# A change to a kernel

A Trainium2 kernel in Tile for eight cores. Each change is traced through the code before it is run; then its result is given, and at the end why.

## The inputs

From the reference program:

~~~python
kernel_name = 'mk_flamingo_gated_d1_seqx_r8_f94d82'
~~~

The reference program's inputs, by name, type and shape, before any split over the cores:

~~~text
x: bfloat16 [64, 128, 128]
ctx_1024: bfloat16 [64, 77, 128]
g_xattn: bfloat16 [1]
g_ffn: bfloat16 [1]
L0_xattn_Wk: bfloat16 [128, 128]
L0_xattn_Wq: bfloat16 [128, 128]
L0_xattn_Wv: bfloat16 [128, 128]
L0_ffn_sim_matrix: bfloat16 [128, 16]
L0_ffn_gates: bfloat16 [16]
L0_ffn_q_proj: bfloat16 [16, 128, 128]
L0_ffn_k_proj: bfloat16 [16, 128, 128]
L0_ffn_v_proj: bfloat16 [16, 128, 128]
L0_ffn_o_proj: bfloat16 [16, 128, 128]
~~~

## The kernel

This version passes the check below. Lines that stand in the diff are not repeated here, as marked.

~~~python
import concourse.bass as bass
from concourse import mybir
from contextlib import ExitStack
from concourse.masks import make_identity
from concourse.libnrt import PhysicalAddress, logical_to_physical_core_id
from concourse.replica_groups import get_dma_mask_from_physical
BF = mybir.dt.bfloat16
F32 = mybir.dt.float32
ALU = mybir.AluOpType
ACTF = mybir.ActivationFunctionType
# ... lines 11 to 26 stand in the diff
def kernel(tc, ins, outs):
# ... lines 28 to 33 stand in the diff
        keep = es.enter_context(tc.sbuf_pool(name="keep", bufs=1))
        dr = es.enter_context(tc.tile_pool(name="dram", bufs=1, space=bass.MemoryType.DRAM))
        psm = es.enter_context(tc.psum_pool(name="psm", bufs=5))
# ... lines 37 to 204 stand in the diff
            n = len(bs)
            b0 = bs[0]
            R = range(n)
            psS = small([128, n, CTX], F32, f"psS{p}")
            for i in R:
# ... lines 210 to 322 stand in the diff
            n = len(GROUPS[p])
# ... lines 324 to 341 stand in the diff
            d = state[p]
            n = len(GROUPS[p])
            R = range(n)
            qk = d["qk"]
            psS = small([128, n, 128], F32, f"psS2{p}")
            for i in R:
# ... lines 348 to 393 stand in the diff
            bs = GROUPS[p]
            for arm in tc.SwitchCoreId([ET.Pool, ET.SP], n=128):
                rank = arm.logical % 8
                home = arm.logical - rank
                if rank == 0:
                    if not entry:
                        cc.wait_entry_barrier(synchronizes=[r[:] for r in recv])
                    tot = 0
                    for r in range(1, 8):
# ... lines 403 to 410 stand in the diff
                    dst = PhysicalAddress.from_phys(logical_to_physical_core_id(home, arm.node_id_4), node_id=arm.node_id_4)
                    m = get_dma_mask_from_physical(arm.pa.phys, dst.phys)
                    cc.remote_dma(recv[p][:, rank, :], ob[:].rearrange("t i c -> t (i c)"), remote_sem=cc.sems[p],
                                  pid=dst.pnc, routing_id=dst.rid, dma_engine_mask=m)
            entry.append(p)
        def run(main, *rest):
            for _ in main:
                for g_ in rest:
                    next(g_, None)
        def chain(*gs):
            for g_ in gs:
                for _ in g_:
                    yield
        def drain(*gs):
# ... lines 425 to 437 stand in the diff
        run(chain(qkv(3), oproj(1)), attn(2), F[4], F[4])
        drain(F[4])
        send(0)
        send(1)
        run(chain(qkv(4), oproj(2)), attn(3))
        send(2)
        A4 = attn(4)
        run(oproj(3), A4, A4)
        drain(A4)
        send(3)
        drain(oproj(4))
        send(4)
~~~

## The check

Each version is built for the chip and then run in the instruction-level simulator with its race detector on. The run must end, and the outputs must be finite and agree with the reference within bounds. A version can fail by a data race, a semaphore race, a deadlock, NaN or inf, wrong values, a read of memory that it has not written, or a refusal by the build. The simulator fills memory that was never written with NaN and refuses most reads of bytes that still belong to an earlier tile. Tile gives a tile its slot at its first write; tiles of one tag take their slots in the order in which the code first writes them, while other ready work may be reordered; a deadlock over slots is found when the kernel is built.

## Change 1, to the kernel above

~~~diff
--- before.py
+++ after.py
@@ -11,16 +11,16 @@
 AX = mybir.AxisListType
 ET = mybir.EngineType
 NB = 8
-T = 128
 C = 128
 E = 16
+EP = 8
 CTX = 77
 EPS = 1e-5
 LN2 = 0.6931471805599453
 RS = 1.0 / (128.0 ** 0.5)
 GROUPS = [[0], [1, 2], [3, 4], [5, 6], [7]]
 NG = len(GROUPS)
-WAITS = 8
+VIA_PE = (0, 1)
 def input_shard_spec():
     ax = ("core_a", "core_b", "hbm")
     return {"x": (ax, None, None), "ctx_1024": (ax, None, None)}
@@ -28,6 +28,7 @@
     nc = tc.nc
     out = outs[0]
     x, ctx = ins["x"], ins["ctx_1024"]
+    V_, A_, P_ = nc.vector, nc.scalar, nc.gpsimd
     with ExitStack() as es:
         cp = es.enter_context(tc.sbuf_pool(name="const", bufs=1))
         sb = es.enter_context(tc.sbuf_pool(name="work", bufs=3))
@@ -37,168 +38,99 @@
         pbg = es.enter_context(tc.psum_pool(name="pbg", bufs=1))
         def small(shape, dt, name):
             return psm.tile(shape, dt, name=name, tag="sm")
-        nc.scalar.preload_act_table_set("natural_log_exp_and_others")
-        ident = cp.tile([128, 128], BF, name="ident")
-        make_identity(nc, ident[:])
-        onesf = cp.tile([128, 128], F32, name="onesf")
-        nc.vector.memset(onesf[:], 1.0)
-        lb = cp.tile([128, 1], F32, name="lb")
-        nc.vector.memset(lb[:], 20.0 * LN2)
-        lb12 = cp.tile([128, 1], F32, name="lb12")
-        nc.vector.memset(lb12[:], 12.0 * LN2)
-        xs0 = cp.tile([128, 1, C], BF, name="xs0")
-        xs1 = cp.tile([128, NB - 1, C], BF, name="xs1")
-        cx = cp.tile([CTX, NB, C], BF, name="cx")
-        wq = cp.tile([128, 128], BF, name="wq")
-        wk = cp.tile([128, 128], BF, name="wk")
-        wv = cp.tile([128, 128], BF, name="wv")
-        sim = cp.tile([128, E], BF, name="sim")
-        gts = cp.tile([128, E], BF, name="gts")
-        gx = cp.tile([128, 1], BF, name="gx")
-        gf = cp.tile([128, 1], BF, name="gf")
-        wts = {n: [cp.tile([128, E // 2, 128], BF, name=f"W{n}{i}") for i in range(2)] for n in "qkvo"}
+        def const(shape, dt, name):
+            return cp.tile(shape, dt, name=name)
+        recv = [keep.tile([128, 8, len(gr) * C], BF, name=f"recv{p}") for p, gr in enumerate(GROUPS)]
+        cc = es.enter_context(tc.collective(replica_groups=[list(range(8))], shared_outs=[r[:] for r in recv], sems=NG))
+        xs0 = const([128, 1, C], BF, "xs0")
+        xs1 = const([128, NB - 1, C], BF, "xs1")
+        cx0 = const([CTX, 1, C], BF, "cx0")
+        cx1 = const([CTX, NB - 1, C], BF, "cx1")
+        wq = const([128, 128], BF, "wq")
+        wk = const([128, 128], BF, "wk")
+        wv = const([128, 128], BF, "wv")
+        sim = const([64, 2, E], BF, "sim")
+        gts = const([128, E], BF, "gts")
+        gx = const([128, 1], BF, "gx")
+        gf = const([128, 1], BF, "gf")
+        wts = {n: [const([128, EP // 2, 2, 128], BF, f"W{n}{i}") for i in range(2)] for n in "qkvo"}
         def xs(b):
             return xs0[:, 0, :] if b == 0 else xs1[:, b - 1, :]
-        xr = x.rearrange("b t c -> t b c")
-        nc.sync.dma_start(out=xs0[:], in_=xr[:, 0:1, :])
-        nc.scalar.dma_start(out=wk[:], in_=ins["L0_xattn_Wk"][:, :])
-        nc.sync.dma_start(out=cx[:], in_=ctx.rearrange("b p c -> p b c"))
-        nc.scalar.dma_start(out=wq[:], in_=ins["L0_xattn_Wq"][:, :])
-        nc.sync.dma_start(out=wv[:], in_=ins["L0_xattn_Wv"][:, :])
-        nc.gpsimd.dma_start(out=gx[:], in_=ins["g_xattn"][:].partition_broadcast(128))
-        nc.gpsimd.dma_start(out=sim[:], in_=ins["L0_ffn_sim_matrix"][:, :])
-        nc.gpsimd.dma_start(out=gts[:], in_=ins["L0_ffn_gates"][:].partition_broadcast(128))
-        nc.gpsimd.dma_start(out=gf[:], in_=ins["g_ffn"][:].partition_broadcast(128))
-        nc.sync.dma_start(out=xs1[:], in_=xr[:, 1:NB, :])
-        for i in range(2):
-            for n_ in "qkv":
-                nc.sync.dma_start(out=wts[n_][i][:], in_=ins[f"L0_ffn_{n_}_proj"][i * 8:i * 8 + 8, :, :].rearrange("e c h -> c e h"))
-        for i in range(2):
-            nc.sync.dma_start(out=wts["o"][i][:], in_=ins["L0_ffn_o_proj"][i * 8:i * 8 + 8, :, :].rearrange("e c h -> c e h"))
-        def wt(n_, e):
-            return wts[n_][e // 8][:, e % 8, :]
-        Sel = cp.tile([128, 4, 128], BF, name="Sel")
-        nc.gpsimd.memset(Sel[:], 0.0)
-        for g_ in range(4):
-            s_ = Sel[32 * g_:32 * g_ + 32]
-            nc.gpsimd.affine_select(out=s_, in_=s_, compare_op=ALU.not_equal, fill=1.0, base=-4 * g_,
-                                    pattern=[[-1, 4], [0, 128]], channel_multiplier=1)
-        recv = [keep.tile([128, 8, len(gr) * C], BF, name=f"recv{p}") for p, gr in enumerate(GROUPS)]
-        cc = es.enter_context(tc.collective(replica_groups=[list(range(8))], shared_outs=[r[:] for r in recv], sems=NG))
-        mv1 = cp.tile([128, NB, 2], F32, name="mv1")
-        rs1 = cp.tile([128, NB], F32, name="rs1")
+        def cx(b):
+            return cx0[:, 0, :] if b == 0 else cx1[:, b - 1, :]
+        def wt(n_, ep, j):
+            return wts[n_][ep // 4][:, ep % 4, j, :]
+        ident = const([128, 128], BF, "ident")
+        ones = const([64, 64], F32, "ones")
+        lb = const([128, 1], F32, "lb")
+        lb12 = const([128, 1], F32, "lb12")
+        Sel = const([128, 2, 2, 64], BF, "Sel")
+        mv1 = const([128, NB, 2], F32, "mv1")
+        rs1 = const([128, NB], F32, "rs1")
         xc = [keep.tile([128, C], F32, name=f"xc{b}") for b in range(NB)]
-        def stats1(lo, hi, eng):
+        rq = const([128, 6], F32, "rq")
+        rqm = const([128, 2], F32, "rqm")
+        wqc = const([128, 128], BF, "wqc")
+        AT = const([128, 128], BF, "AT")
+        vm6 = const([128, 6], F32, "vm6")
+        vm = const([128, 2], F32, "vm")
+        wvE = const([128, C + 1], BF, "wvE")
+        sn = const([64, 2, E], BF, "sn")
+        sg = const([128, E], F32, "sg")
+        sq = const([64, 2, E], F32, "sq")
+        rn = const([64, E], F32, "rn")
+        tgx = const([128, 1], F32, "tgx")
+        tgf = const([128, 1], F32, "tgf")
+        xT, cT, G, V = {}, {}, {}, {}
+        def stats1(lo, hi):
             for b in range(lo, hi):
                 st = sb.tile([128, 6], F32, name=f"st1_{b}", tag="st1")
-                nc.vector.bn_stats(out=st[:], in_=xs(b))
-                nc.vector.bn_aggr(out=mv1[:, b, :], in_=st[:])
-                nc.gpsimd.tensor_scalar(out=xc[b][:], in0=xs(b), scalar1=mv1[:, b, 0:1], scalar2=None, op0=ALU.subtract)
+                V_.bn_stats(out=st[:], in_=xs(b))
+                V_.bn_aggr(out=mv1[:, b, :], in_=st[:])
+                P_.tensor_scalar(out=xc[b][:], in0=xs(b), scalar1=mv1[:, b, 0:1], scalar2=None, op0=ALU.subtract)
+        def scale1(lo, hi):
             r = rs1[:, lo:hi]
-            nc.vector.tensor_scalar(out=r, in0=mv1[:, lo:hi, 1], scalar1=EPS, scalar2=128.0, op0=ALU.add, op1=ALU.mult)
-            nc.scalar.activation(out=r, in_=r, func=ACTF.Ln)
-            nc.scalar.activation(out=r, in_=r, func=ACTF.Exp, scale=-0.5)
-        xT = {}
-        def transpose_x(bs, name):
+            V_.tensor_scalar(out=r, in0=mv1[:, lo:hi, 1], scalar1=EPS, scalar2=128.0, op0=ALU.add, op1=ALU.mult)
+            A_.activation(out=r, in_=r, func=ACTF.Ln)
+            A_.activation(out=r, in_=r, func=ACTF.Exp, scale=-0.5)
+        def tr_x(bs, name):
             ps = small([128, len(bs), 128], BF, "psX" + name)
             for i, b in enumerate(bs):
                 nc.tensor.transpose(out=ps[:, i, :], in_=xs(b), identity=ident[:])
-            t_ = cp.tile([128, len(bs), 128], BF, name="xT" + name)
-            nc.scalar.copy(out=t_[:], in_=ps[:])
+            t_ = const([128, len(bs), 128], BF, "xT" + name)
+            A_.copy(out=t_[:], in_=ps[:])
             for i, b in enumerate(bs):
                 xT[b] = t_[:, i, :]
-        cT, G, V = {}, {}, {}
-        def transpose_ctx(bs, name):
+        def tr_ctx(bs, name):
             ps = small([128, len(bs), CTX + 1], BF, "psC" + name)
             for i, b in enumerate(bs):
-                nc.tensor.transpose(out=ps[:, i, 0:CTX], in_=cx[:, b, :], identity=ident[0:CTX, 0:CTX])
-            t_ = cp.tile([128, len(bs), CTX], BF, name="cT" + name)
-            nc.scalar.copy(out=t_[:], in_=ps[:, :, 0:CTX])
+                nc.tensor.transpose(out=ps[:, i, 0:CTX], in_=cx(b), identity=ident[0:CTX, 0:CTX])
+            t_ = const([128, len(bs), CTX], BF, "cT" + name)
+            A_.copy(out=t_[:], in_=ps[:, :, 0:CTX])
             for i, b in enumerate(bs):
                 cT[b] = t_[:, i, :]
             return t_
-        def keys(t_, bs, name):
-            g = cp.tile([128, len(bs), CTX], BF, name="G" + name)
-            for lo in range(0, len(bs), 4):
-                n = min(4, len(bs) - lo)
-                ps = small([128, n, CTX], F32, f"psG{name}{lo}")
-                nc.tensor.matmul(ps[:], lhsT=AT[:], rhs=t_[:, lo:lo + n, :], start=True, stop=True)
-                nc.scalar.copy(out=g[:, lo:lo + n, :], in_=ps[:])
-            for i, b in enumerate(bs):
-                G[b] = g[:, i, :]
+        def keys(t_, bs, lo, hi, name):
+            n = hi - lo
+            g = const([128, n, CTX], BF, "G" + name)
+            ps = small([128, n, CTX], F32, f"psG{name}")
+            nc.tensor.matmul(ps[:], lhsT=AT[:], rhs=t_[:, lo:hi, :], start=True, stop=True)
+            A_.copy(out=g[:], in_=ps[:])
+            for i in range(n):
+                G[bs[lo + i]] = g[:, i, :]
         def values(bs, name):
             ps = small([CTX, len(bs), C + 1], F32, "psV" + name)
             for i, b in enumerate(bs):
                 nc.tensor.matmul(ps[:, i, :], lhsT=cT[b], rhs=wvE[:], start=True, stop=True)
-            v = cp.tile([CTX, len(bs), C + 1], BF, name="V" + name)
-            nc.scalar.mul(out=v[:], in_=ps[:], mul=tgx[0:CTX, 0:1])
+            v = const([CTX, len(bs), C + 1], BF, "V" + name)
+            A_.mul(out=v[:], in_=ps[:], mul=tgx[0:CTX, 0:1])
             for i, b in enumerate(bs):
                 V[b] = v[:, i, :]
-        stats1(0, 1, None)
-        transpose_x([0], "0")
-        rq = cp.tile([128, 6], F32, name="rq")
-        rqm = cp.tile([128, 2], F32, name="rqm")
-        nc.vector.bn_stats(out=rq[:], in_=wq[:])
-        nc.vector.bn_aggr(out=rqm[:], in_=rq[:])
-        wqc = cp.tile([128, 128], BF, name="wqc")
-        nc.vector.tensor_scalar(out=wqc[:], in0=wq[:], scalar1=rqm[:, 0:1], scalar2=None, op0=ALU.subtract)
-        psA = small([128, 128], F32, "psA")
-        nc.tensor.matmul(psA[:], lhsT=wk[:], rhs=wqc[:], start=True, stop=True)
-        AT = cp.tile([128, 128], BF, name="AT")
-        nc.vector.tensor_copy(out=AT[:], in_=psA[:])
-        t0 = transpose_ctx([0], "0")
-        keys(t0, [0], "0")
-        def tanh(src, name):
-            t_ = cp.tile([128, 1], F32, name=name)
-            nc.scalar.activation(out=t_[:], in_=src[:], func=ACTF.Exp, scale=2.0)
-            nc.vector.tensor_scalar(out=t_[:], in0=t_[:], scalar1=1.0, scalar2=None, op0=ALU.add)
-            nc.vector.reciprocal(out=t_[:], in_=t_[:])
-            nc.vector.tensor_scalar(out=t_[:], in0=t_[:], scalar1=-2.0, scalar2=1.0, op0=ALU.mult, op1=ALU.add)
-            return t_
-        tgx = tanh(gx, "tgx")
-        psW = small([128, 128], BF, "psW")
-        nc.tensor.transpose(out=psW[:], in_=wv[:], identity=ident[:])
-        vm6 = cp.tile([128, 6], F32, name="vm6")
-        vm = cp.tile([128, 2], F32, name="vm")
-        nc.vector.bn_stats(out=vm6[:], in_=psW[:])
-        nc.vector.bn_aggr(out=vm[:], in_=vm6[:])
-        wvE = cp.tile([128, C + 1], BF, name="wvE")
-        nc.vector.tensor_scalar(out=wvE[:, 0:C], in0=psW[:], scalar1=vm[:, 0:1], scalar2=None, op0=ALU.subtract)
-        nc.vector.tensor_copy(out=wvE[:, C:C + 1], in_=vm[:, 0:1])
-        values([0], "0")
+        def tanh_tail(t_):
+            V_.tensor_scalar(out=t_[:], in0=t_[:], scalar1=1.0, scalar2=None, op0=ALU.add)
+            V_.reciprocal(out=t_[:], in_=t_[:])
+            V_.tensor_scalar(out=t_[:], in0=t_[:], scalar1=-2.0, scalar2=1.0, op0=ALU.mult, op1=ALU.add)
         state = [dict() for _ in range(NG)]
-        def setup_rest():
-            transpose_x(list(range(1, 5)), "1")
-            t1 = transpose_ctx(list(range(1, NB)), "1")
-            stats1(1, NB, None)
-            yield
-            keys(t1, list(range(1, NB)), "1")
-            yield
-            values([1, 2], "1")
-            transpose_x(list(range(5, NB)), "2")
-            yield
-            values([3, 4], "2")
-            yield
-            values([5, 6], "3")
-            values([7], "4")
-            yield
-        sn = cp.tile([128, E], BF, name="sn")
-        sg = cp.tile([128, E], F32, name="sg")
-        tgf = []
-        def setup_router():
-            sq = cp.tile([128, E], F32, name="sq")
-            nc.vector.tensor_tensor(out=sq[:], in0=sim[:], in1=sim[:], op=ALU.mult)
-            psN = small([128, E], F32, "psN")
-            nc.tensor.matmul(psN[:], lhsT=onesf[:], rhs=sq[:], start=True, stop=True)
-            rn = cp.tile([128, E], F32, name="rn")
-            nc.vector.tensor_scalar(out=rn[:], in0=psN[:], scalar1=1e-24, scalar2=None, op0=ALU.max)
-            nc.scalar.activation(out=rn[:], in_=rn[:], func=ACTF.Ln, scale=2.0 ** 24)
-            nc.scalar.activation(out=rn[:], in_=rn[:], func=ACTF.Exp, scale=-0.5, bias=lb12[:, 0:1])
-            nc.vector.scalar_tensor_tensor(out=sn[:], in0=sim[:], scalar=RS, in1=rn[:], op0=ALU.mult, op1=ALU.mult)
-            nc.scalar.activation(out=sg[:], in_=gts[:], func=ACTF.Exp, scale=-1.0)
-            nc.vector.tensor_scalar(out=sg[:], in0=sg[:], scalar1=1.0, scalar2=None, op0=ALU.add)
-            nc.vector.reciprocal(out=sg[:], in_=sg[:])
-            tgf.append(tanh(gf, "tgf"))
         def front(p):
             d = state[p]
             bs = GROUPS[p]
@@ -210,113 +142,136 @@
                 nc.tensor.matmul(psS[:, i, :], lhsT=xT[bs[i]], rhs=G[bs[i]], start=True, stop=True)
             yield
             nb = sb.tile([128, n], F32, name=f"nb{p}", tag="nb")
-            nc.vector.tensor_reduce(out=nb[:], in_=psS[:], axis=AX.X, op=ALU.max, negate=True)
-            nc.vector.tensor_tensor(out=nb[:], in0=nb[:], in1=rs1[:, b0:b0 + n], op=ALU.mult)
+            V_.tensor_reduce(out=nb[:], in_=psS[:], axis=AX.X, op=ALU.max, negate=True)
+            V_.tensor_tensor(out=nb[:], in0=nb[:], in1=rs1[:, b0:b0 + n], op=ALU.mult)
             yield
             P = sb.tile([128, n, CTX], BF, name=f"P{p}", tag="P")
             al = sb.tile([128, n], F32, name=f"al{p}", tag="al")
             for i in R:
-                nc.scalar.activation(out=P[:, i, :], in_=psS[:, i, :], func=ACTF.Exp, scale=rs1[:, b0 + i:b0 + i + 1], bias=nb[:, i:i + 1], accum_out=al[:, i:i + 1])
+                A_.activation(out=P[:, i, :], in_=psS[:, i, :], func=ACTF.Exp, scale=rs1[:, b0 + i:b0 + i + 1], bias=nb[:, i:i + 1], accum_out=al[:, i:i + 1])
             yield
             psP = small([CTX, n, 128], BF, f"psP{p}")
             for i in R:
                 nc.tensor.transpose(out=psP[:, i, :], in_=P[:, i, :], identity=ident[:])
-            nc.vector.reciprocal(out=al[:], in_=al[:])
+            V_.reciprocal(out=al[:], in_=al[:])
             yield
             PT = sb.tile([CTX, n, 128], BF, name=f"PT{p}", tag="PT")
-            nc.scalar.copy(out=PT[:], in_=psP[:])
+            A_.copy(out=PT[:], in_=psP[:])
             yield
             psAt = small([128, n, C + 1], F32, f"psAt{p}")
             for i in R:
                 nc.tensor.matmul(psAt[:, i, :], lhsT=PT[:, i, :], rhs=V[bs[i]], start=True, stop=True)
             yield
             x1c = keep.tile([128, n, C], BF, name=f"x1c{p}")
-            m1 = sb.tile([128, n], F32, name=f"m1_{p}", tag="m1_")
-            for i in R:
-                nc.vector.scalar_tensor_tensor(out=x1c[:, i, :], in0=psAt[:, i, 0:C], scalar=al[:, i:i + 1], in1=xc[bs[i]][:], op0=ALU.mult, op1=ALU.add)
-            yield
-            nc.vector.tensor_tensor(out=m1[:], in0=psAt[:, :, C], in1=al[:], op=ALU.mult)
-            nc.vector.tensor_tensor(out=m1[:], in0=m1[:], in1=mv1[:, b0:b0 + n, 0], op=ALU.add)
-            psH = small([128, n, 128], BF, f"psH{p}")
-            for i in R:
-                nc.tensor.transpose(out=psH[:, i, :], in_=x1c[:, i, :], identity=ident[:])
+            for i in R:
+                V_.scalar_tensor_tensor(out=x1c[:, i, :], in0=psAt[:, i, 0:C], scalar=al[:, i:i + 1], in1=xc[bs[i]][:], op0=ALU.mult, op1=ALU.add)
+            yield
+            psH = small([128, 2, n, 128], BF, f"psH{p}")
+            for i in R:
+                for j in range(2):
+                    for s in range(2):
+                        nc.tensor.transpose(out=psH[64 * s:64 * s + 64, j, i, :], in_=x1c[:, i, :].rearrange("t (r j) -> t j r", j=2)[:, j, :], identity=ident[:], tile_position=(0, 64 * s))
             ssq = sb.tile([128, n], F32, name=f"ssq{p}", tag="ssq")
             junk = sb.tile([128, n, C], BF, name=f"junk{p}", tag="junk")
             for i in R:
-                nc.scalar.activation(out=junk[:, i, :], in_=x1c[:, i, :], func=ACTF.Square, accum_out=ssq[:, i:i + 1])
-            yield
-            hT = sb.tile([128, n, 128], BF, name=f"hT{p}", tag="hT")
-            nc.vector.tensor_copy(out=hT[:], in_=psH[:])
-            yield
-            r2 = sb.tile([128, 2, n], F32, name=f"r2{p}", tag=f"r2{p}")
-            nc.vector.tensor_scalar(out=r2[:, 0, :], in0=ssq[:], scalar1=1.0 / C, scalar2=EPS, op0=ALU.mult, op1=ALU.add)
-            nc.vector.tensor_scalar(out=r2[:, 1, :], in0=ssq[:], scalar1=1.0 / C, scalar2=1e-24 / 128.0 * EPS, op0=ALU.mult, op1=ALU.max)
+                A_.activation(out=junk[:, i, :], in_=x1c[:, i, :], func=ACTF.Square, accum_out=ssq[:, i:i + 1])
+            yield
+            hT = sb.tile([128, 2, n, 128], BF, name=f"hT{p}", tag="hT")
+            V_.tensor_copy(out=hT[:], in_=psH[:])
+            yield
+            r2 = keep.tile([128, 2, n], F32, name=f"r2{p}")
+            V_.tensor_scalar(out=r2[:, 1, :], in0=ssq[:], scalar1=1.0 / C, scalar2=1e-24 / 128.0 * EPS, op0=ALU.mult, op1=ALU.max)
+            V_.tensor_scalar(out=r2[:, 0, :], in0=ssq[:], scalar1=1.0 / C, scalar2=EPS, op0=ALU.mult, op1=ALU.add)
             psL = small([128, n, E], F32, f"psL{p}")
             for i in R:
-                nc.tensor.matmul(psL[:, i, :], lhsT=hT[:, i, :], rhs=sn[:], start=True, stop=True)
-            nc.scalar.activation(out=r2[:], in_=r2[:], func=ACTF.Ln, scale=2.0 ** 40)
-            nc.scalar.activation(out=r2[:], in_=r2[:], func=ACTF.Exp, scale=-0.5, bias=lb[:, 0:1])
+                for j in range(2):
+                    nc.tensor.matmul(psL[:, i, :], lhsT=hT[0:64, j, i, :], rhs=sn[:, j, :], start=j == 0, stop=j == 1)
+            A_.activation(out=r2[:], in_=r2[:], func=ACTF.Ln, scale=2.0 ** 40)
+            A_.activation(out=r2[:], in_=r2[:], func=ACTF.Exp, scale=-0.5, bias=lb[:, 0:1])
             yield
             L = sb.tile([128, n, E], F32, name=f"L{p}", tag="L")
             m8 = sb.tile([128, n, 8], F32, name=f"m8{p}", tag="m8")
             for i in R:
-                nc.vector.scalar_tensor_tensor(out=L[:, i, :], in0=psL[:, i, :], scalar=r2[:, 1, i:i + 1], in1=sg[:], op0=ALU.mult, op1=ALU.subtract)
-            for i in R:
-                nc.vector.max(out=m8[:, i, :], in_=L[:, i, :])
+                V_.scalar_tensor_tensor(out=L[:, i, :], in0=psL[:, i, :], scalar=r2[:, 1, i:i + 1], in1=sg[:], op0=ALU.mult, op1=ALU.subtract)
+            for i in R:
+                V_.max(out=m8[:, i, :], in_=L[:, i, :])
             yield
             mp = sb.tile([128, n], F32, name=f"mp{p}", tag="mp")
-            nc.vector.tensor_scalar(out=mp[:], in0=m8[:, :, 0], scalar1=0.0, scalar2=None, op0=ALU.max)
+            V_.tensor_scalar(out=mp[:], in0=m8[:, :, 0], scalar1=0.0, scalar2=None, op0=ALU.max)
+            ex = sb.tile([128, n, E], F32, name=f"ex{p}", tag="ex")
+            for i in R:
+                V_.tensor_scalar(out=ex[:, i, :], in0=L[:, i, :], scalar1=0.0, scalar2=mp[:, i:i + 1], op0=ALU.max, op1=ALU.subtract)
+            A_.activation(out=ex[:], in_=ex[:], func=ACTF.Exp)
+            c4 = sb.tile([128, n], F32, name=f"c4{p}", tag="c4")
+            V_.tensor_scalar(out=c4[:], in0=m8[:, :, 0], scalar1=0.0, scalar2=4.0, op0=ALU.is_gt, op1=ALU.mult)
             thr = sb.tile([128, n], F32, name=f"th{p}", tag="th")
-            nc.vector.scalar_tensor_tensor(out=thr[:], in0=m8[:, :, 0], scalar=0.0, in1=m8[:, :, 1], op0=ALU.is_gt, op1=ALU.add)
-            ex = sb.tile([128, n, E], F32, name=f"ex{p}", tag="ex")
-            nc.vector.scalar_tensor_tensor(out=ex[:], in0=L[:], scalar=0.0, in1=mp[:].unsqueeze(2).to_broadcast([128, n, E]), op0=ALU.max, op1=ALU.subtract)
-            nc.scalar.activation(out=ex[:], in_=ex[:], func=ACTF.Exp)
-            mk = sb.tile([128, n, E], F32, name=f"mk{p}", tag="mk")
-            nc.vector.tensor_tensor(out=mk[:], in0=L[:], in1=thr[:].unsqueeze(2).to_broadcast([128, n, E]), op=ALU.is_ge)
-            nc.vector.scalar_tensor_tensor(out=mk[:], in0=L[:], scalar=0.0, in1=mk[:], op0=ALU.is_gt, op1=ALU.max)
-            yield
-            nc.vector.tensor_tensor(out=ex[:], in0=ex[:], in1=mk[:], op=ALU.mult)
+            for i in R:
+                V_.tensor_scalar(out=thr[:, i:i + 1], in0=c4[:, i:i + 1], scalar1=m8[:, i, 1:2], scalar2=1e-37, op0=ALU.add, op1=ALU.min)
+            yield
             sw = sb.tile([128, n], F32, name=f"sw{p}", tag="sw")
-            nc.vector.tensor_reduce(out=sw[:], in_=ex[:], axis=AX.X, op=ALU.add)
-            nc.vector.reciprocal(out=sw[:], in_=sw[:])
-            nc.vector.tensor_tensor(out=sw[:], in0=sw[:], in1=r2[:, 0, :], op=ALU.mult)
-            yield
-            W = keep.tile([128, n, E, 128], BF, name=f"W{p}")
-            k = 8 if p == 0 else n
-            wr = sb.tile([128, k, E], BF, name=f"wr{p}", tag=f"wr{min(p, 1)}")
-            nc.vector.tensor_tensor(out=wr[:], in0=ex[:].to_broadcast([128, k, E]), in1=sw[:].unsqueeze(2).to_broadcast([128, k, E]), op=ALU.mult)
-            psT = small([k * E, 128], BF, f"psT{p}")
-            nc.tensor.transpose(out=psT[:], in_=wr[:], identity=ident[:])
-            yield
-            wT = sb.tile([k * E, 128], BF, name=f"wT{p}", tag=f"wT{min(p, 1)}")
-            nc.vector.tensor_copy(out=wT[:], in_=psT[:])
-            yield
-            Z = sb.tile([128, n, E, 128], BF, name=f"Z{p}", tag="Z")
-            x1r = keep.tile([128, n, C], F32, name=f"x1r{p}")
-            d.update(W=W, r2=r2, Z=Z, x1r=x1r)
-            if p == 0:
-                pw = [small([128, 4, 128], F32, f"psB{g_}") for g_ in range(4)]
-                for i in range(4):
+            for i in R:
+                V_.scalar_tensor_tensor(out=ex[:, i, :], in0=L[:, i, :], scalar=thr[:, i:i + 1], in1=ex[:, i, :], op0=ALU.is_ge, op1=ALU.mult, accum_out=sw[:, i:i + 1])
+            V_.reciprocal(out=sw[:], in_=sw[:])
+            yield
+            if p in VIA_PE:
+                wr = sb.tile([128, n, 8, 2, EP], BF, name=f"wr{p}", tag=f"wr{p}")
+            else:
+                wr = sb.tile([128, 2, EP, n], BF, name=f"wr{p}", tag="wr")
+            for i in R:
+                src = ex[:, i, :].rearrange("t (ep s) -> t s ep", s=2)
+                dst = wr[:, :, :, i]
+                if p in VIA_PE:
+                    dst = wr[:, i]
+                    src = src.unsqueeze(1).to_broadcast([128, 8, 2, EP])
+                V_.tensor_scalar(out=dst, in0=src, scalar1=sw[:, i:i + 1], scalar2=r2[:, 0, i:i + 1], op0=ALU.mult, op1=ALU.mult)
+            W = keep.tile([128, EP, n, 128], BF, name=f"W{p}")
+            Z = sb.tile([128, EP, 2, n, 128], BF, name=f"Z{p}", tag="Z")
+            d.update(W=W, r2=r2, Z=Z)
+            def zmul(e0, e1):
+                k = e1 - e0
+                V_.tensor_tensor(out=Z[:, e0:e1].rearrange("q e j b t -> q e j (b t)"),
+                                     in0=W[:, e0:e1].rearrange("q e b t -> q e (b t)").unsqueeze(2).to_broadcast([128, k, 2, n * 128]),
+                                     in1=hT[:].rearrange("q j b t -> q j (b t)").unsqueeze(1).to_broadcast([128, k, 2, n * 128]), op=ALU.mult)
+            if p in VIA_PE:
+                psT = small([128, n, 128], BF, f"psT{p}")
+                for i in R:
+                    nc.tensor.transpose(out=psT[:, i, :], in_=wr[:, i].rearrange("t d s ep -> t (d s ep)"), identity=ident[:])
+                yield
+                wT = sb.tile([128, n, 128], BF, name=f"wT{p}", tag="wTp")
+                V_.tensor_copy(out=wT[:], in_=psT[:])
+                yield
+                pw = [small([128, 2, n, 128], F32, f"psB{p}_{g_}") for g_ in range(4)]
+                for i in range(2):
                     for g_ in range(4):
                         r_ = slice(32 * g_, 32 * g_ + 32)
-                        nc.tensor.matmul(pw[g_][:, i, :], lhsT=Sel[r_, i, :], rhs=wT[r_, :], start=True, stop=True, tile_position=(32 * g_, 0))
+                        nc.tensor.matmul(pw[g_][:, i], lhsT=Sel[r_, i], rhs=wT[r_], start=True, stop=True, tile_position=(32 * g_, 0))
                 yield
                 for g_ in range(4):
-                    nc.scalar.copy(out=W[:, 0, 4 * g_:4 * g_ + 4, :], in_=pw[g_][:])
-                    nc.vector.tensor_tensor(out=Z[:, 0, 4 * g_:4 * g_ + 4, :], in0=W[:, 0, 4 * g_:4 * g_ + 4, :], in1=hT[:, 0, :].unsqueeze(1).to_broadcast([128, 4, 128]), op=ALU.mult)
+                    A_.copy(out=W[:, 2 * g_:2 * g_ + 2], in_=pw[g_][:])
+                    zmul(2 * g_, 2 * g_ + 2)
+                    yield
             else:
+                psT = small([n * E, 128], BF, f"psT{p}")
+                nc.tensor.transpose(out=psT[:], in_=wr[:].rearrange("t s ep b -> t (s ep b)"), identity=ident[:])
+                yield
+                wT = sb.tile([n * E, 128], BF, name=f"wT{p}", tag="wTd")
+                V_.tensor_copy(out=wT[:], in_=psT[:])
                 wd = dr.tile([n * E, 128], BF, name=f"wd{p}")
                 nc.sync.dma_start(out=wd[:], in_=wT[:])
-                nc.sync.dma_start(out=W[:], in_=wd[:].rearrange("(b e) t -> b e t", b=n).partition_broadcast(128))
-                for _ in range(WAITS):
-                    yield
-                for q in range(2):
-                    for i in R:
-                        es_ = slice(q * 8, q * 8 + 8)
-                        nc.vector.tensor_tensor(out=Z[:, i, es_, :], in0=W[:, i, es_, :], in1=hT[:, i, :].unsqueeze(1).to_broadcast([128, 8, 128]), op=ALU.mult)
-                        yield
-            for i in R:
-                nc.gpsimd.tensor_scalar(out=x1r[:, i, :], in0=x1c[:, i, :], scalar1=m1[:, i:i + 1], scalar2=None, op0=ALU.add)
+                for s in range(2):
+                    nc.sync.dma_start(out=W[64 * s:64 * s + 64].rearrange("q e b t -> q (e b t)"),
+                                      in_=wd[8 * n * s:8 * n * (s + 1), :].rearrange("r t -> (r t)").partition_broadcast(64))
+                for _ in range(6):
+                    yield
+                for q in range(0, EP, 2):
+                    zmul(q, q + 2)
+                    yield
+            x1r = keep.tile([128, n, C], F32, name=f"x1r{p}")
+            m1 = sb.tile([128, n], F32, name=f"m1_{p}", tag="m1_")
+            for i in R:
+                V_.scalar_tensor_tensor(out=m1[:, i:i + 1], in0=psAt[:, i, C:C + 1], scalar=al[:, i:i + 1], in1=mv1[:, b0 + i, 0:1], op0=ALU.mult, op1=ALU.add)
+                P_.tensor_scalar(out=x1r[:, i, :], in0=x1c[:, i, :], scalar1=m1[:, i:i + 1], scalar2=None, op0=ALU.add)
+            d.update(x1r=x1r)
             yield
         def qkv(p):
             d = state[p]
@@ -324,18 +279,19 @@
             Z = d["Z"]
             psQK = pbg.tile([128, 2, n, 128], F32, name=f"psQK{p}", tag="qk")
             psV = pbg.tile([128, n, 128], F32, name=f"psVV{p}", tag="v")
-            for e in range(E):
-                f, l = e == 0, e == E - 1
-                nc.tensor.matmul(psQK[:, 0], lhsT=wt("q", e), rhs=Z[:, :, e, :], start=f, stop=l, skip_group_check=True)
-                nc.tensor.matmul(psQK[:, 1], lhsT=wt("k", e), rhs=Z[:, :, e, :], start=False, stop=l, skip_group_check=True)
-                for i in range(n):
-                    nc.tensor.matmul(psV[:, i, :], lhsT=Z[:, i, e, :], rhs=wt("v", e), start=f and i == 0, stop=l, skip_group_check=True)
-                if e % 2 == 1 and not l:
+            for ep in range(EP):
+                for j in range(2):
+                    f, l = ep + j == 0, ep == EP - 1 and j == 1
+                    nc.tensor.matmul(psQK[:, 0], lhsT=wt("q", ep, j), rhs=Z[:, ep, j], start=f, stop=l, skip_group_check=True)
+                    nc.tensor.matmul(psQK[:, 1], lhsT=wt("k", ep, j), rhs=Z[:, ep, j], start=False, stop=l, skip_group_check=True)
+                    for i in range(n):
+                        nc.tensor.matmul(psV[:, i, :], lhsT=Z[:, ep, j, i, :], rhs=wt("v", ep, j), start=f and i == 0, stop=l, skip_group_check=True)
+                if ep < EP - 1:
                     yield
             qk = sb.tile([128, 2, n, 128], BF, name=f"qk{p}", tag="qk")
             v = sb.tile([128, n, 128], BF, name=f"v{p}", tag="vv")
-            nc.scalar.copy(out=qk[:], in_=psQK[:])
-            nc.scalar.copy(out=v[:], in_=psV[:])
+            A_.copy(out=qk[:], in_=psQK[:])
+            V_.tensor_copy(out=v[:], in_=psV[:])
             d.update(qk=qk, v=v)
             yield
         def attn(p):
@@ -348,46 +304,55 @@
                 nc.tensor.matmul(psS[:, i, :], lhsT=qk[:, 0, i, :], rhs=qk[:, 1, i, :], start=True, stop=True)
             yield
             mx = sb.tile([128, n], F32, name=f"mx2{p}", tag="mx2")
-            nc.vector.tensor_reduce(out=mx[:], in_=psS[:], axis=AX.X, op=ALU.max, negate=True)
-            nc.vector.tensor_scalar(out=mx[:], in0=mx[:], scalar1=RS, scalar2=None, op0=ALU.mult)
+            V_.tensor_reduce(out=mx[:], in_=psS[:], axis=AX.X, op=ALU.max, negate=True)
+            V_.tensor_scalar(out=mx[:], in0=mx[:], scalar1=RS, scalar2=None, op0=ALU.mult)
             P = sb.tile([128, n, 128], BF, name=f"P2{p}", tag="P2")
             al2 = sb.tile([128, n], F32, name=f"al2{p}", tag="al2")
             for i in R:
-                nc.scalar.activation(out=P[:, i, :], in_=psS[:, i, :], func=ACTF.Exp, scale=RS, bias=mx[:, i:i + 1], accum_out=al2[:, i:i + 1])
+                A_.activation(out=P[:, i, :], in_=psS[:, i, :], func=ACTF.Exp, scale=RS, bias=mx[:, i:i + 1], accum_out=al2[:, i:i + 1])
             yield
             psP = small([128, n, 128], BF, f"psP2{p}")
             for i in R:
                 nc.tensor.transpose(out=psP[:, i, :], in_=P[:, i, :], identity=ident[:])
             PT = sb.tile([128, n, 128], BF, name=f"PT2{p}", tag="PT2")
-            nc.scalar.copy(out=PT[:], in_=psP[:])
-            yield
-            psO = small([128, n, 128], F32, f"psO{p}")
-            for i in R:
-                nc.tensor.matmul(psO[:, i, :], lhsT=d["v"][:, i, :], rhs=PT[:, i, :], start=True, stop=True)
-            oT = sb.tile([128, n, 128], BF, name=f"oT{p}", tag="oT")
-            nc.scalar.copy(out=oT[:], in_=psO[:])
-            nc.vector.tensor_tensor(out=al2[:], in0=al2[:], in1=d["r2"][:, 0, :], op=ALU.mult)
-            nc.vector.reciprocal(out=al2[:], in_=al2[:])
-            nc.vector.tensor_scalar(out=al2[:], in0=al2[:], scalar1=tgf[0][:, 0:1], scalar2=None, op0=ALU.mult)
-            yield
-            Z2 = sb.tile([128, n, E, 128], BF, name=f"Z2{p}", tag="Z2")
-            for i in R:
-                for q in range(2):
-                    es_ = slice(q * 8, q * 8 + 8)
-                    nc.vector.tensor_tensor(out=Z2[:, i, es_, :], in0=d["W"][:, i, es_, :], in1=oT[:, i, :].unsqueeze(1).to_broadcast([128, 8, 128]), op=ALU.mult)
-                yield
+            A_.copy(out=PT[:], in_=psP[:])
+            yield
+            psO = small([128, 2, n, 128], F32, f"psO{p}")
+            for i in R:
+                for j in range(2):
+                    for s in range(2):
+                        nc.tensor.matmul(psO[64 * s:64 * s + 64, j, i, :], lhsT=d["v"][:, i, :].rearrange("t (r j) -> t j r", j=2)[:, j, :], rhs=PT[:, i, :], start=True, stop=True, tile_position=(0, 64 * s))
+            oT = sb.tile([128, 2, n, 128], BF, name=f"oT{p}", tag="oT")
+            A_.copy(out=oT[:], in_=psO[:])
+            V_.tensor_tensor(out=al2[:], in0=al2[:], in1=d["r2"][:, 0, :], op=ALU.mult)
+            V_.reciprocal(out=al2[:], in_=al2[:])
+            V_.tensor_scalar(out=al2[:], in0=al2[:], scalar1=tgf[:, 0:1], scalar2=None, op0=ALU.mult)
+            yield
+            Z2 = sb.tile([128, EP, 2, n, 128], BF, name=f"Z2{p}", tag="Z2")
             d.update(Z2=Z2, al2=al2)
+            W = d["W"]
+            for e0 in range(0, EP, 2):
+                V_.tensor_tensor(out=Z2[:, e0:e0 + 2].rearrange("q e j b t -> q e j (b t)"),
+                                 in0=W[:, e0:e0 + 2].rearrange("q e b t -> q e (b t)").unsqueeze(2).to_broadcast([128, 2, 2, n * 128]),
+                                 in1=oT[:].rearrange("q j b t -> q j (b t)").unsqueeze(1).to_broadcast([128, 2, 2, n * 128]), op=ALU.mult)
+                if e0 == EP // 2 - 2:
+                    yield
+            yield
         def oproj(p):
             d = state[p]
             n = len(GROUPS[p])
             ob = keep.tile([128, n, C], BF, name=f"ob{p}")
             ps = pbg.tile([128, n, 128], F32, name=f"psOo{p}", tag="o")
+            for ep in range(EP):
+                for j in range(2):
+                    for i in range(n):
+                        nc.tensor.matmul(ps[:, i, :], lhsT=d["Z2"][:, ep, j, i, :], rhs=wt("o", ep, j), start=ep + j + i == 0, stop=ep == EP - 1 and j == 1, skip_group_check=True)
+                if ep % 4 == 3:
+                    yield
             for i in range(n):
-                for e in range(E):
-                    nc.tensor.matmul(ps[:, i, :], lhsT=d["Z2"][:, i, e, :], rhs=wt("o", e), start=e == 0, stop=e == E - 1, skip_group_check=True)
-                nc.vector.scalar_tensor_tensor(out=ob[:, i, :], in0=ps[:, i, :], scalar=d["al2"][:, i:i + 1], in1=d["x1r"][:, i, :], op0=ALU.mult, op1=ALU.add)
-                yield
+                V_.scalar_tensor_tensor(out=ob[:, i, :], in0=ps[:, i, :], scalar=d["al2"][:, i:i + 1], in1=d["x1r"][:, i, :], op0=ALU.mult, op1=ALU.add)
             d.update(ob=ob)
+            yield
         entry = []
         def send(p):
             ob = state[p]["ob"]
@@ -403,8 +368,8 @@
                         m = get_dma_mask_from_physical(
                             logical_to_physical_core_id(home + r, arm.node_id_4), arm.pa.phys)
                         tot += bin(m).count("1")
+                    nc.sync.dma_start(out=out[bs[0]:bs[0] + len(bs), :, :].rearrange("b t c -> t b c"), in_=ob[:])
                     cc.wait_inc(cc.sems[p], tot, acquire=[recv[p][:]])
-                    nc.sync.dma_start(out=out[bs[0]:bs[0] + len(bs), :, :].rearrange("b t c -> t b c"), in_=ob[:])
                     for i, b in enumerate(bs):
                         nc.sync.dma_start(out=out.rearrange("(r b) t c -> b t r c", r=8)[b, :, 1:8, :], in_=recv[p][:, 1:8, i * C:(i + 1) * C])
                 else:
@@ -425,13 +390,139 @@
             for g_ in gs:
                 for _ in g_:
                     pass
-        setup_router()
         F = [front(p) for p in range(NG)]
-        run(F[0], chain(SR := setup_rest(), F[1]))
-        drain(SR)
-        run(qkv(0), F[1], F[1], F[2])
-        drain(F[1])
-        run(qkv(1), attn(0), F[2], F[2], F[3])
+        f0 = lambda: next(F[0], None)
+        f1 = lambda: next(F[1], None)
+        B1 = list(range(1, NB))
+        with tc.manual_schedule(engines={ET.PE, ET.DVE, ET.Activation, ET.Pool, ET.SP}):
+            xr = x.rearrange("b t c -> t b c")
+            cr = ctx.rearrange("b p c -> p b c")
+            nc.sync.dma_start(out=wq[:], in_=ins["L0_xattn_Wq"][:, :])
+            A_.dma_start(out=wk[:], in_=ins["L0_xattn_Wk"][:, :])
+            A_.preload_act_table_set("natural_log_exp_and_others")
+            make_identity(nc, ident[:])
+            P_.dma_start(out=gx[:], in_=ins["g_xattn"][:].partition_broadcast(128))
+            P_.dma_start(out=sim[:], in_=ins["L0_ffn_sim_matrix"].rearrange("(r j) e -> r j e", j=2))
+            P_.dma_start(out=gts[:], in_=ins["L0_ffn_gates"][:].partition_broadcast(128))
+            P_.dma_start(out=gf[:], in_=ins["g_ffn"][:].partition_broadcast(128))
+            nc.sync.dma_start(out=cx0[:], in_=cr[:, 0:1, :])
+            nc.sync.dma_start(out=xs0[:], in_=xr[:, 0:1, :])
+            nc.sync.dma_start(out=wv[:], in_=ins["L0_xattn_Wv"][:, :])
+            nc.sync.dma_start(out=cx1[:], in_=cr[:, 1:NB, :])
+            nc.sync.dma_start(out=xs1[:], in_=xr[:, 1:NB, :])
+            for grp in ((0, "qkv"), (1, "qkv"), (0, "o"), (1, "o")):
+                for n_ in grp[1]:
+                    src = ins[f"L0_ffn_{n_}_proj"].rearrange("e c h -> (e c h)").rearrange("(ep q f) -> q ep f", ep=EP, f=256)
+                    nc.sync.dma_start(out=wts[n_][grp[0]][:].rearrange("q e j h -> q e (j h)"), in_=src[:, grp[0] * 4:grp[0] * 4 + 4, :])
+            V_.memset(ones[:], 1.0)
+            V_.memset(lb[:], 20.0 * LN2)
+            V_.memset(lb12[:], 12.0 * LN2)
+            V_.bn_stats(out=rq[:], in_=wq[:])
+            V_.bn_aggr(out=rqm[:], in_=rq[:])
+            V_.tensor_scalar(out=wqc[:], in0=wq[:], scalar1=rqm[:, 0:1], scalar2=None, op0=ALU.subtract)
+            psA = small([128, 128], F32, "psA")
+            nc.tensor.matmul(psA[:], lhsT=wk[:], rhs=wqc[:], start=True, stop=True)
+            t0 = tr_ctx([0], "0")
+            tr_x([0], "0")
+            V_.tensor_copy(out=AT[:], in_=psA[:])
+            stats1(0, 1)
+            scale1(0, 1)
+            keys(t0, [0], 0, 1, "0")
+            f0()
+            A_.activation(out=tgx[:], in_=gx[:], func=ACTF.Exp, scale=2.0)
+            psW = small([128, 128], BF, "psW")
+            nc.tensor.transpose(out=psW[:], in_=wv[:], identity=ident[:])
+            V_.bn_stats(out=vm6[:], in_=psW[:])
+            V_.bn_aggr(out=vm[:], in_=vm6[:])
+            f0()
+            f0()
+            V_.tensor_scalar(out=wvE[:, 0:C], in0=psW[:], scalar1=vm[:, 0:1], scalar2=None, op0=ALU.subtract)
+            V_.tensor_copy(out=wvE[:, C:C + 1], in_=vm[:, 0:1])
+            tanh_tail(tgx)
+            t1 = tr_ctx(B1, "1")
+            values([0], "0")
+            f0()
+            V_.tensor_tensor(out=sq[:], in0=sim[:], in1=sim[:], op=ALU.mult)
+            stats1(1, 3)
+            f0()
+            f0()
+            tr_x([1, 2], "1")
+            keys(t1, B1, 0, 2, "1")
+            f0()
+            scale1(1, 3)
+            psN = small([64, E], F32, "psN")
+            for j in range(2):
+                nc.tensor.matmul(psN[:], lhsT=ones[:], rhs=sq[:, j, :], start=j == 0, stop=j == 1)
+            V_.tensor_scalar(out=rn[:], in0=psN[:], scalar1=1e-24, scalar2=None, op0=ALU.max)
+            A_.activation(out=rn[:], in_=rn[:], func=ACTF.Ln, scale=2.0 ** 24)
+            A_.activation(out=rn[:], in_=rn[:], func=ACTF.Exp, scale=-0.5, bias=lb12[0:64, 0:1])
+            f0()
+            f0()
+            V_.scalar_tensor_tensor(out=sn[:], in0=sim[:], scalar=RS, in1=rn[:].unsqueeze(1).to_broadcast([64, 2, E]), op0=ALU.mult, op1=ALU.mult)
+            A_.activation(out=sg[:], in_=gts[:], func=ACTF.Exp, scale=-1.0)
+            V_.tensor_scalar(out=sg[:], in0=sg[:], scalar1=1.0, scalar2=None, op0=ALU.add)
+            V_.reciprocal(out=sg[:], in_=sg[:])
+            f0()
+            f1()
+            values([1, 2], "1")
+            P_.memset(Sel[:], 0.0)
+            for g_ in range(4):
+                s_ = Sel[32 * g_:32 * g_ + 32]
+                P_.affine_select(out=s_, in_=s_, compare_op=ALU.not_equal, fill=1.0, base=-2 * g_,
+                                 pattern=[[-1, 2], [-8, 2], [0, 64]], channel_multiplier=1)
+            f0()
+            f1()
+            f0()
+            f1()
+            f0()
+            f0()
+            f1()
+            f0()
+            f1()
+            f0()
+            f1()
+            f0()
+            f1()
+            f0()
+            f0()
+            f0()
+            q0 = qkv(0)
+            next(q0)
+            f1()
+            f1()
+            next(q0)
+            f1()
+            f1()
+            next(q0)
+            f1()
+            f1()
+            next(q0)
+            f1()
+            f1()
+            f1()
+            next(q0)
+            f1()
+            f1()
+            next(q0)
+            f1()
+            f1()
+            f0()
+            next(q0)
+            drain(q0)
+            drain(F[1])
+            drain(F[0])
+            stats1(3, NB)
+            scale1(3, NB)
+            A_.activation(out=tgf[:], in_=gf[:], func=ACTF.Exp, scale=2.0)
+            tanh_tail(tgf)
+        tr_x([3, 4, 5, 6], "2")
+        keys(t1, B1, 2, 4, "2")
+        values([3, 4], "2")
+        keys(t1, B1, 4, 7, "3")
+        tr_x([7], "3")
+        values([5, 6], "3")
+        values([7], "4")
+        run(qkv(1), attn(0), F[2], F[2], F[2], F[3])
         drain(F[2])
         run(chain(qkv(2), oproj(0)), attn(1), F[3], F[3], F[4])
         drain(F[3])
~~~

### Trace

1. The hunks, in order:
   - Constants: `T` and `WAITS` go; `EP = 8` and `VIA_PE = (0, 1)` come.
   - Setup: constant tiles are declared first, and ctx is split into `cx0`/`cx1`. Weights become [128, 4, 2, 128], and `Sel` becomes [128, 2, 2, 64]. The helpers `tr_x`, `keys` and `values` draw from tag "sm".
   - `front`: `psH` and `hT` gain a j axis, and the router mask is rewritten. A PE broadcast path serves p = 0 and 1. `m1` moves to the last segment.
   - `qkv`, `attn`, `oproj`: loops run over ep and j; `psO` is [128, 2, n, 128].
   - `send`: the rank's own output DMA moves ahead of `cc.wait_inc`.
   - Driver: `tc.manual_schedule(engines={ET.PE, ET.DVE, ET.Activation, ET.Pool, ET.SP})` now encloses a hand-written interleaving of `f0`, `f1` and `q0`.

2. PSUM size. `psm` has `bufs=5` under the single tag "sm", and `pbg` has `bufs=1` with tags qk, v and o. That is 5 + 3 = 8 banks, which is all that the Trainium skill's PSUM page gives a partition. With n = 2, `pw` is 2·2·128·4 = 2048 bytes and `psO` is the same; `psC1` is 7·78·2 = 1092. Each fits one bank, so at most five "sm" tiles can be live.

3. Router mask. `c4` is 4 when the top logit is positive, and `thr = min(m8[1] + c4, 1e-37)`. With a positive top, the second is above about -2, so `thr` is 1e-37 and `is_ge` selects the positive logits. Otherwise `thr` is the second value and two experts are kept. This is the old rule; it closes.

4. Broadcast through `Sel`. A row r of a 32-row group is filled where r = 2g + i + 8s. `wr` is laid out as (d, s, ep), so row 8s + ep with ep = 2g + i carries the wanted weight. Output column 64s + q goes to that half of the partitions, and `pw[g_][:, i]` lands in `W[:, 2g + i]`. The indices agree.

5. First writers. `sn`, `sg` and `rn` are written before `f0` reaches segment 10. `G` and `V` for 1 and 2 come from `keys(t1, B1, 0, 2, "1")` and `values([1, 2], "1")`; the first stands before `f1` segment 1, the second before segment 6. `xc1` and `xc2` come from `stats1(1, 3)`. `tgf` is written inside the block, before any `attn`. No missing writer shows.

6. Segments of `front` for p in `VIA_PE`, one per yield:
   - 1 psS, 2 nb, 3 P, 4 psP, 5 PT, 6 psAt, 7 x1c, 8 psH, 9 hT, 10 psL, 11 L.
   - 12 ex and thr, 13 sw, 14 psT, 15 wT, 16 the four `pw` matmul groups.
   - 17 to 20, one `A_.copy` and one `zmul` each; 21 `m1` and `x1r`.

   The last reader of `psAt` is now `V_.scalar_tensor_tensor(out=m1[:, i:i + 1], in0=psAt[:, i, C:C + 1], ...)` in segment 21. So `psAt{p}` keeps its slot from segment 6 to segment 21.

7. Calls before `q0`. `f0` runs 1 after `keys(t0, ...)`, 2 and 3 after `psW`, 4 after `values([0], "0")`, and 5 and 6 after `stats1(1, 3)`. It runs 7 after the second `keys`, 8 and 9 after `rn`, and 10 after `sg`. Then `f1` runs 1, and after `Sel` the order is f0 11, f1 2, f0 12, f1 3, f0 13, f0 14, f1 4, f0 15, f1 5, f0 16, f1 6, f0 17, f1 7, f0 18, 19, 20. So at `q0 = qkv(0)`, `front(0)` has done 20 segments and `front(1)` has done 7. `psAt0` is still unread by its `m1`.

8. Do the first four `pw` tiles already overrun the slots? At f0 segment 16 `psT0` has been copied by segment 15 and `psP1` by f1 segment 5. Live are `psAt0` and four `psB0_*`, exactly 5. `psAt1` (f1 segment 6) then waits on PE for the copy of `psB0_0` in f0 segment 17. That copy is on ACT and needs only matmuls issued on PE before `psAt1`. With each engine following its own order this wait ends, and `psAt1` takes that slot.

9. Calls after `q0`: f1 8, 9; then 10, 11; then 12, 13; then 14, 15, 16; then 17, 18; then 19, 20; and only then `f0()`, which is segment 21. `psH1`, `psL1` and `psT1` come and go through free slots, since their readers stand in the next segments. At f1 segment 16 both `psAt0` and `psAt1` are live: their `m1` reads are in f0 21 and f1 21, both later in the code. Three slots remain and `pw` needs four: demand 6 against 5.

10. Can one `pw` tile finish early and lend its slot? The loop is `for i in range(2): for g_ in range(4):`, so PE first does i = 0 with g = 0, 1, 2, 3 and only then i = 1. `psB1_0`, `psB1_1` and `psB1_2` take the three free slots. `psB1_3` gets its first write before any i = 1 matmul, so none of the first three is complete or copied. The fourth must wait for `psAt0` or `psAt1`.

11. Who releases them?
    - `psAt0` is freed by DVE in f0 segment 21, placed after f1 segments 17 to 20 on DVE.
    - Segment 17 holds `zmul(0, 2)` on DVE, which reads `W[:, 0:2]` written by `A_.copy(out=W[:, 2 * g_:2 * g_ + 2], in_=pw[g_][:])`.
    - That copy needs the i = 1, g = 0 matmul on PE, which stands behind the first write of `psB1_3`, which waits for a slot.

    `psAt1` is worse: it is freed in f1 segment 21, by `drain(F[1])`. The chain PE → DVE → ACT → PE closes on itself.

12. Could the order be loosened? The `m1` of `front(0)` has its data early, and a free scheduler could lift it over the `zmul` calls. But the block is `manual_schedule` over engines that include PE, DVE and Activation, and its interleaving by hand has meaning only if these engines keep the written order. Under that reading the wait cannot end, and Tile finds a slot cycle when the kernel is built.

13. Remaining places. In `send`, the DMA of `ob` only reads, and the wait keeps its total `tot` and its acquire of `recv[p]`; moving the DMA ahead changes no count. In `qkv`, q starts the shared `psQK` bank and k uses `start=False`. The PSUM page says a first-matmul flag clears the whole bank's bits on the quadrants that the matmul writes, here all of them, so k's first write overwrites; this is sound. `m1` has one PSUM tensor input, which that page permits VectorE.

14. Weighing. Arithmetic and first writes close. The slot count at f1 segment 16 does not: two held `psAt` tiles and four `pw` tiles on five buffers, with the release ordered behind the consumers of the waiting tiles. It does not depend on timing and is met at build. The forecast is a slot deadlock; the one reservation is how strictly the manual schedule keeps DVE order.

Verdict before the run: it deadlocks (chance of passing: 6 in 100).

### Result

The version deadlocked.

~~~text
concourse.bass_interp.DeadlockException: Deadlock detected!
Tile psB1_3_479 (needed by I-483, InstMatmult from kernel.py::247) is waiting for a slot of tag 'sm' of pool 'psm' (bufs=5); all of that tag's slots are held by psAt0_266, psAt1_380, psB1_0_476, psB1_1_477, psB1_2_478.
If the tiles on a line above must be live at the same time, raise bufs= for their tag or give some of them another tag.
Core 0, ins I-484, InstMatmult from kernel.py::247 deadlocked waiting for instruction I-483, InstMatmult from kernel.py::247 to start in instruction I-484
Core 0, ins I-485, InstMatmult from kernel.py::247 deadlocked waiting for instruction I-484, InstMatmult from kernel.py::247 to start in instruction I-485
Core 0, ins I-488, InstMatmult from kernel.py::285 deadlocked waiting for instruction I-487, InstMatmult from kernel.py::247 to start in instruction I-488
Core 0, ins I-489, InstMatmult from kernel.py::286 deadlocked waiting for instruction I-488, InstMatmult from kernel.py::285 to start in instruction I-489
Core 0, ins I-490, InstMatmult from kernel.py::288 deadlocked waiting for instruction I-489, InstMatmult from kernel.py::286 to start in instruction I-490
Core 0, ins I-491, InstMatmult from kernel.py::285 deadlocked waiting for instruction I-488, InstMatmult from kernel.py::285 to start in instruction I-491
Core 0, ins I-491, InstMatmult from kernel.py::285 deadlocked waiting for instruction I-490, InstMatmult from kernels/tile_own_2
~~~

## Trying a fix

Steps 9 to 11 found this: psB1_3 finds the five slots held by psAt0, psAt1, psB1_0, psB1_1 and psB1_2. A repair has to read each psAt's column C right after x1c; raising bufs would exceed eight banks. The message is cut at its end.

~~~diff
--- before.py
+++ after.py
@@ -166,4 +166,7 @@
             for i in R:
                 V_.scalar_tensor_tensor(out=x1c[:, i, :], in0=psAt[:, i, 0:C], scalar=al[:, i:i + 1], in1=xc[bs[i]][:], op0=ALU.mult, op1=ALU.add)
+            m1 = sb.tile([128, n], F32, name=f"m1_{p}", tag="m1_")
+            for i in R:
+                V_.scalar_tensor_tensor(out=m1[:, i:i + 1], in0=psAt[:, i, C:C + 1], scalar=al[:, i:i + 1], in1=mv1[:, b0 + i, 0:1], op0=ALU.mult, op1=ALU.add)
             yield
             psH = small([128, 2, n, 128], BF, f"psH{p}")
@@ -268,7 +271,5 @@
                     yield
             x1r = keep.tile([128, n, C], F32, name=f"x1r{p}")
-            m1 = sb.tile([128, n], F32, name=f"m1_{p}", tag="m1_")
-            for i in R:
-                V_.scalar_tensor_tensor(out=m1[:, i:i + 1], in0=psAt[:, i, C:C + 1], scalar=al[:, i:i + 1], in1=mv1[:, b0 + i, 0:1], op0=ALU.mult, op1=ALU.add)
+            for i in R:
                 P_.tensor_scalar(out=x1r[:, i, :], in0=x1c[:, i, :], scalar1=m1[:, i:i + 1], scalar2=None, op0=ALU.add)
             d.update(x1r=x1r)
~~~

Both psAt tiles are now read out in segment 7, so f1 segment 16 needs four slots of five, and f0 segment 16 with psAt1 needs exactly five. The small m1 tiles live longer, from segment 7 to the last segment, within three buffers, since m1_3 can wait for m1_0. mv1 is written before segment 7 in each group. The remaining risk is a later fault, past the block, that the deadlock hid. Chance of passing: 88 in 100.

The patched version passed the check.

The run confirms that releasing both `psAt` tiles in segment 7 ends the slot cycle, and no fault behind it showed; the patched version was not run on a chip. For the check, the patch cures the fault. It gives up only the late place of `m1`: on DVE these reads now stand ahead of the `hT` copy. `x1r` stays in the last segment, and the manual schedule and the PE broadcast for p = 1 stay whole. The try said that a repair has to read each column C right after `x1c`; that is one repair, not the only one. By the slot count, calling f0 segment 21 before f1 segment 16 would free `psAt0` and leave `psAt1` and four `pw` tiles, five on five buffers; that was not run.

## Why change 1 failed

Tiles of one tag share its `bufs`, and a slot comes back only after the last read or write of its tile. Under an order written by hand, the last reads of the tiles that hold the tag's slots must not all stand behind work that needs the waiting tile. Before the change, the `m1` read stood in the segment after `x1c`, four `pw` tiles served only p = 0, and no `tc.manual_schedule` stood there.

On a chip. The build stops while the instructions are being ordered, so no program exists and nothing reaches a chip.

The trace in hindsight. The forecast was right. Step 9 decided it: it placed f1 segment 16 before f0 segment 21 and counted six tiles on five buffers. Steps 10 and 11 closed the two exits, an early `pw` release and an early `psAt` release. Step 12 rested on a reading of `tc.manual_schedule`, that PE, DVE and Activation keep the written order; the result bears that out for this cycle. The patched version leaves the written interleaving of `f0`, `f1` and `q0` alone and passes, so that interleaving is feasible once the slots are returned early.

To carry over. When a change moves the last read of a PSUM tile later under a hand-ordered schedule, list at each first write which tiles of that tag still await a read, and compare the number, the new tile included, with `bufs`. If it exceeds `bufs`, follow what every releasing read waits for, by written order on its own engine and by data from the others. If each such chain leads back to the waiting tile's first write, the wait cannot end; here it ran through a `zmul` on DVE, a copy on ACT and a matmul on PE of another `pw` tile.
